# A change to a kernel

A Trainium2 kernel in raw Bass. Each change is traced through the code before it is run; then its result is given, and at the end why.

## The inputs

From the reference program:

~~~python
kernel_name = 'mk_hybrid_d4_jaxref_r8_be2e78'
~~~

The reference program's inputs, by name, type and shape:

~~~text
L0_attn_a_x: float32 [8, 256, 128]
L0_attn_a_in_proj_w: float32 [128, 512]
L0_attn_a_conv_w: float32 [256, 1, 4]
L0_attn_a_conv_b: float32 [256]
L0_attn_a_x_proj_w: float32 [256, 96]
L0_attn_a_dt_proj_w: float32 [64, 256]
L0_attn_a_dt_proj_b: float32 [256]
L0_attn_a_A_log: float32 [256, 16]
L0_attn_a_D: float32 [256]
L0_attn_a_out_proj_w: float32 [256, 128]
L0_attn_b_ln_g: float32 [128]
L0_attn_b_ln_b: float32 [128]
L0_attn_b_Wq: float32 [128, 128]
L0_attn_b_bq: float32 [128]
L0_attn_b_Wk: float32 [128, 128]
L0_attn_b_bk: float32 [128]
L0_attn_b_Wv: float32 [128, 128]
L0_attn_b_bv: float32 [128]
L0_ffn_gate_wi: float32 [128, 512]
L0_ffn_gate_bi: float32 [512]
L0_ffn_gate_wo: float32 [512, 128]
L0_ffn_gate_bo: float32 [128]
L0_ffn_exp_wi: float32 [8, 128, 512]
L0_ffn_exp_bi: float32 [8, 512]
L0_ffn_exp_wo: float32 [8, 512, 128]
L0_ffn_exp_bo: float32 [8, 128]
L1_attn_a_Wq: float32 [1024, 128]
L1_attn_a_bq: float32 [1024]
L1_attn_a_Wk: float32 [1024, 128]
L1_attn_a_bk: float32 [1024]
L1_attn_a_Wv: float32 [1024, 128]
L1_attn_a_bv: float32 [1024]
L1_attn_a_cqw: float32 [1024, 4]
L1_attn_a_cqb: float32 [1024]
L1_attn_a_ckw: float32 [1024, 4]
L1_attn_a_ckb: float32 [1024]
L1_attn_a_cvw: float32 [1024, 4]
L1_attn_a_cvb: float32 [1024]
L1_attn_a_Wo: float32 [128, 1024]
L1_attn_a_bo: float32 [128]
L1_attn_b_q_w: float32 [128, 128]
L1_attn_b_k_w: float32 [128, 128]
L1_attn_b_v_w: float32 [128, 128]
L1_attn_b_b_w: float32 [4, 128]
L1_attn_b_q_cw: float32 [128, 4]
L1_attn_b_k_cw: float32 [128, 4]
L1_attn_b_v_cw: float32 [128, 4]
L1_attn_b_fir_short_w: float32 [4, 32, 5]
L1_attn_b_fir_long_w: float32 [4, 32, 64]
L1_attn_b_mlp1_w: float32 [128, 144]
L1_attn_b_mlp1_b: float32 [128]
L1_attn_b_mlp2_w: float32 [4, 128]
L1_attn_b_mlp2_b: float32 [4]
L1_attn_b_logit_temp: float32 [1]
L1_attn_b_conv_res_logit: float32 [4]
L1_attn_b_norm_w: float32 [32]
L1_attn_b_o_w: float32 [128, 128]
L1_ffn_W_r: float32 [128, 128]
L1_ffn_W_k: float32 [128, 128]
L1_ffn_W_v: float32 [128, 128]
L1_ffn_mu_r: float32 [128]
L1_ffn_mu_k: float32 [128]
L2_attn_a_w_in: float32 [128, 256]
L2_attn_a_b_in: float32 [256]
L2_attn_a_w_gate: float32 [128, 256]
L2_attn_a_b_gate: float32 [256]
L2_attn_a_A: float32 [256, 16, 16]
L2_attn_a_B_ssm: float32 [256, 16]
L2_attn_a_C_ssm: float32 [256, 16]
L2_attn_a_w_out: float32 [256, 128]
L2_attn_a_b_out: float32 [128]
L2_attn_b_weight_qkv: float32 [128, 384]
L2_attn_b_out_w: float32 [128, 128]
L2_attn_b_out_b: float32 [128]
L2_ffn_W: float32 [128, 128]
L2_ffn_b: float32 [128]
L2_ffn_lora_down: float32 [4, 100]
L2_ffn_lora_up: float32 [50, 4]
L2_ffn_down_aux: float32 [100, 128]
L2_ffn_up_aux: float32 [128, 50]
L3_attn_a_W_q: float32 [128, 128]
L3_attn_a_b_q: float32 [128]
L3_attn_a_W_k: float32 [128, 128]
L3_attn_a_b_k: float32 [128]
L3_attn_a_W_v: float32 [128, 128]
L3_attn_a_b_v: float32 [128]
L3_attn_a_W_o: float32 [128, 128]
L3_attn_a_b_o: float32 [128]
L3_attn_b_w_qkv: float32 [384, 128]
L3_attn_b_w_out: float32 [128, 128]
L3_ffn_w1_w: float32 [512, 128]
L3_ffn_w1_s: float32 [512]
L3_ffn_w2_w: float32 [512, 128]
L3_ffn_w2_s: float32 [512]
L3_ffn_h1_w: float32 [512, 512]
L3_ffn_h1_s: float32 [512]
L3_ffn_h2_w: float32 [512, 512]
L3_ffn_h2_s: float32 [512]
L3_ffn_w3_w: float32 [128, 512]
L3_ffn_w3_s: float32 [128]
~~~

## The kernel

This version passes the check below. Parts that the changes do not touch are left out, as marked.

~~~python
from contextlib import ExitStack
import numpy as np
import concourse.bass as bass
from concourse import mybir
F32 = mybir.dt.float32
F16 = mybir.dt.float16
BF16 = mybir.dt.bfloat16
ALU = mybir.AluOpType
ACT = mybir.ActivationFunctionType
X = mybir.AxisListType.X
P = 128
BATCHES = 8
T = 256
SEQS = 2
TOK = SEQS * T
NT = TOK // P
PASSES = BATCHES // SEQS
TPS = T // P
# ... lines 19 to 34 left out
        self.lane, self.ins, self.at = lane, ins, at
    def then_inc(self, signal, by=1):
        self.lane.weave.raised(self.lane, signal, self.ins, by, self.at)
        return self
# ... lines 39 to 46 left out
        self.end = self.STRETCH
# ... lines 48 to 70 left out
        self.blocks = np.zeros((4, 4))
# ... lines 72 to 81 left out
class Lane:
# ... lines 83 to 89 left out
    def wait_ge(self, signal, n):
        return signal, n
    def sent(self, ins, cost, tail):
# ... lines 93 to 95 left out
    def array(self, ins, cost, narrow=False, rows=slice(0, 4), cols=slice(0, 4)):
# ... lines 97 to 99 left out
        end = begin + cost * slow
        if not narrow:
            e.clock.worked(begin, end)
        e.blocks[rows, cols] = end
# ... lines 104 to 106 left out
    def matmul(self, out, lhsT, rhs, **kw):
        n = columns(rhs)
        ins = self.real.matmul(out, lhsT, rhs, **kw)
        cost = max(n / 600, 0.223) if lhsT.dtype == F32 else max(n / 2400, 0.06)
        if "tile_position" not in kw:
            return self.array(ins, cost, n <= 4)
        r, c = kw["tile_position"]
        return self.array(ins, cost, n <= 4, slice(r // 32, (r + lhsT.shape[0] + 31) // 32),
                          slice(c // 32, (c + lhsT.shape[-1] + 31) // 32))
    def transpose(self, out, a, ident):
        return self.array(self.real.transpose(out, a, ident), 0.109)
    def activation(self, out, a, func, **kw):
        table = FUNCTION_SETS.get(func)
        if table is not None and table != self.engine.table:
            self.engine.table = table
            self.engine.free += 1.3
            if table is EXP_AND_LN:
                self.real.preload_act_table_set(EXP_AND_LN)
        return self.sent(self.real.activation(out, a, func, **kw), 0.13 + columns(out) / 1150, 0.14)
# ... lines 126 to 133 left out
    def tensor_tensor(self, out, a, b, op):
        return self.vector(self.real.tensor_tensor(out, a, b, op), columns(out), out, a, b)
# ... lines 136 to 143 left out
    def tensor_copy(self, out, a):
        return self.vector(self.real.tensor_copy(out, a), columns(out), out, a)
# ... lines 146 to 160 left out
class Weave:
# ... lines 162 to 211 left out
    def run(self):
# ... lines 213 to 228 left out
        left = [(l.engine.name, l.rank, l.asked[0].name, l.asked[1], len(l.asked[0].times))
# ... lines 230 to 232 left out
class Stream:
# ... lines 234 to 237 left out
    def ps(self, i):
        return self.m.ps[:, self.bank + i, :]
    def tiles(self, i):
        return self.ps(i).rearrange("p (t n) -> p t n", t=NT)
    def tiled(self, i, n):
        return self.m.ps[:, self.bank + i:self.bank + i + n, :]
class Arena:
    def __init__(self, m, first, size):
        self.m, self.at, self.end = m, first, first + size
    def place(self, shape, dt=F32, name="buf"):
        n = 1
        for d in shape[1:]:
            n *= d
        n *= 4 if dt == F32 else 2
        a = self.m.tensor(name, shape, dt, self.at)
        self.at += (n + 31) // 32 * 32
        assert self.at <= self.end, (name, self.at - self.end)
        return a
    def many(self, **shapes):
        return Named({k: self.place(*((s, F32) if not isinstance(s, tuple) else s), name=k)
                      for k, s in shapes.items()})
class Layer:
# ... lines 260 to 268 left out
    def past(self, lane, names=None):
        chosen = self.signals if names is None else [self.s[n] for n in names.split()]
        self.m.weave.retire(lane, chosen)
# ... lines 272 to 278 left out
def tile(a, t):
    return a[:, t * P:(t + 1) * P]
def tile_of(t):
    return slice(t * P, (t + 1) * P)
# ... lines 283 to 292 left out
def normalize(m, st, L, a, x, tok, moved, bank=0, gamma=None, beta=None, when=None, group=None):
    s = L.s
    b = a.many(stats=[P, NT, 6], moments=[P, NT, 2], shifted=[P, NT], rstd=[P, NT])
    before = st.xs
# ... lines 297 to 327 left out
    def scalar(act):
        yield from root(act)
        yield act.wait_ge(s.turned, NT)
        src = st.ps(bank) if len(moved.shape) == 2 else seqs(st.ps(bank))
# ... lines 332 to 337 left out
def mamba(m, st, x):
    w = m.w
    ED, N, RANK = 2, 16, 64
    L = Layer(m, NORM + "projected copied gated cleared convolved active low_made low_copied stepped pick thrice bc "
              "absolute decayed logged rectified delta rate dx b_spread c_spread c_copied blank decay drive state part "
              "added skipped output projected_out summed")
# ... lines 344 to 348 left out
    first, then = Arena(m, a.at, a.end - a.at), Arena(m, a.at, a.end - a.at)
    c_ = first.many(conv_in=[P, ED, SEQS, 3 + T], soft=[P, ED, TOK], low=[RANK, TOK], bc_rest=[96, TOK],
# ... lines 351 to 519 left out
    return L.run(PE=tensor, ACT=scalar, DVE=vector, POOL=pool)
SELU_ALPHA = 1.6732632423543772848170429916717
SELU_SCALE = 1.0507009873554804934193349852946
def experts(m, st, x):
# ... lines 524 to 527 left out
    RING = 3
    L = Layer(m, NORM + "up grown fell hidden down logits top both share weight scaled combined turned_w "
              "turned_copied bias summed")
# ... lines 531 to 637 left out
    return L.run(PE=tensor, ACT=scalar, DVE=vector)
def linear_attention(m, st, x):
    w = m.w
    H, D = 16, 8
    G = NT * H
    L = Layer(m, NORM + "inner_stats inner_moments inner_shifted inner_rstd inner_centred inner_turned inner_xT "
              "q k v k_bias k_inverse q_bias peak q_low q_exp total q_share kpeak k_exp k_share turned_k turned_q kt qt "
              "v_done mixed mix_done out summed")
# ... lines 646 to 654 left out
    heads = lambda q: q.rearrange("p t (h d) -> p (t h) d", d=D)
    spread = lambda q: q.unsqueeze(2).to_broadcast([P, G, D])
# ... lines 657 to 742 left out
    return L.run(PE=tensor, ACT=scalar, DVE=vector)
def windowed_attention(m, st, x):
    w = m.w
    CT, D = 8, 64
    WINDOW = 64
    NEAR = P + WINDOW
    KEYS = NEAR + P
    TURN = 64
    RING = 2
    L = Layer(m, NORM + "cleared projected copied begun convolved squared fill_q fill_k fill_v root_log root "
              "k_log k_root v_copied cosed sined rotated scaled scores exps mixed sum_log inverse normed out kept "
              "back biased summed")
# ... lines 755 to 757 left out
    b = a.many(conv_in=[P, 2, SEQS, 3 + T], conv=[P, 4, TOK], turned=[P, 2, TOK], qk=[P, 2, 2, TOK],
               square=[P, 2, TOK], k_inv=[P, 2, NT, 2], v=[P, 2, NT, P], probs=[P, RING, 2, KEYS],
# ... lines 760 to 771 left out
    def tensor(pe):
# ... lines 773 to 805 left out
        def score(u):
# ... lines 807 to 812 left out
            qs, ks = b.qk[:, g % 2, 0, :], b.qk[:, g % 2, 1, :]
            for j, h in enumerate(halves):
                pe.matmul(st.ps(2 + j)[:, 0:NEAR], ks[h, at:at + P], qs[h, at:at + NEAR], start=True, stop=False,
                          tile_position=(D * j, 0), skip_group_check=True)
# ... lines 817 to 819 left out
            for j in range(2):
                pe.matmul(st.ps(2 + j)[:, 0:KEYS], m.ident16[:, :], m.far[:, :], start=False, stop=True,
                          skip_group_check=True).then_inc(s.scores)
        def mix(u):
# ... lines 824 to 827 left out
            for bank, left in ((2, lambda t, h: v[:, TPS * q + t, h]), (3, lambda t, h: m.ones[:, :])):
                for j, h in enumerate(halves):
                    pe.matmul(st.ps(bank)[h, 0:NEAR], left(0, h), pr[:, j, 0:NEAR], start=True, stop=False,
                              tile_position=(0, D * j), skip_group_check=True)
                for j, h in enumerate(halves):
                    mm = pe.matmul(st.ps(bank)[h, P:T], left(1, h), pr[:, j, NEAR:KEYS], start=False, stop=True,
                                   tile_position=(0, D * j), skip_group_check=True)
# ... lines 835 to 841 left out
        for g in range(CT):
            more = g + 1 < CT
# ... lines 844 to 862 left out
    def scalar(act):
# ... lines 864 to 885 left out
        def square(g, r):
            k = 3 * g + r
            yield act.wait_ge(s.convolved, 3 * (k + 1))
            if g >= 1:
                yield act.wait_ge((s.scaled, s.fill_k)[r], g)
            act.activation(b.square[:, r, :], b.conv[:, place(k), :], ACT.Square).then_inc(s.squared)
# ... lines 892 to 909 left out
        def exps(u):
            g, q = part(u)
            yield act.wait_ge(s.k_root, g + 1)
            if u >= RING:
                yield act.wait_ge(s.mixed, u - RING + 1)
            for j in range(2):
                yield act.wait_ge(s.scores, 2 * u + j + 1)
                for i, (at, n) in enumerate(((0, NEAR), (NEAR, P))):
                    act.activation(b.probs[:, u % RING, j, at:at + n], st.ps(2 + j)[:, at:at + n], ACT.Exp,
                                   scale=b.k_inv[:, g % 2, TPS * q + i, j:j + 1]).then_inc(s.exps)
# ... lines 920 to 932 left out
        for g in range(CT):
            more = g + 1 < CT
# ... lines 935 to 950 left out
        act.activation(b.oT[:, 0, :], st.ps(0), ACT.Copy).then_inc(s.kept)
    def vector(ve):
# ... lines 953 to 978 left out
        def scale(g):
# ... lines 980 to 982 left out
            ve.tensor_tensor(qk, qk, b.square[:, 0, :], ALU.mult).then_inc(s.scaled)
# ... lines 984 to 996 left out
        for g in range(CT):
            more = g + 1 < CT
# ... lines 999 to 1022 left out
    def sync(sp):
        H = TURN // 2
        for g in range(CT):
            for r in range(2):
# ... lines 1027 to 1030 left out
                src, dst = b.conv[:, place(k), :], b.turned[:, r, :]
                for at in range(0, P, H):
                    to = at + H if at % TURN == 0 else at - H
                    sp.dma_start(dst[to:to + H, :], src[at:at + H, :]).then_inc(turns[r], 16)
    st.xs += 1
    return L.run(PE=tensor, ACT=scalar, DVE=vector, POOL=pool, SP=sync)
def channel_mix(m, st, x):
    w = m.w
    L = Layer(m, NORM + "cleared rest part mixed r k relued squared gated v y summed")
# ... lines 1040 to 1063 left out
    def tensor(pe):
# ... lines 1065 to 1072 left out
        yield pe.wait_ge(s.squared, 1)
# ... lines 1074 to 1076 left out
    def scalar(act):
# ... lines 1078 to 1081 left out
        act.activation(b.k[:, :], b.k[:, :], ACT.Square).then_inc(s.squared)
# ... lines 1083 to 1085 left out
    return L.run(PE=tensor, ACT=scalar, DVE=vector)
def delta_rule(m, st, x):
    w = m.w
    H, D, CH = 4, 32, 32
    LONG, SHORT = 64, 5
    PAD = LONG - 1
    PER = P // CH
    BY_PE, BY_VECTOR = 16, 30
    RING = 3
    LEVELS = 5
    S = 4
# ... lines 1097 to 1104 stand in the diff
    s = L.s
    a = Arena(m, st.first, st.size)
    n_ = normalize(m, st, L, a, x, st.tok[:, :, :], st.xT[:, :])
    xT = st.xT
    o = a.many(src=[P, 4, NT, P])
    mark = a.at
    b = a.many(v_in=[P, SEQS, PAD + T], long=[P, TOK], k=[P, NT, P], qn=[P, TOK], kn=[P, TOK], kbn=[P, TOK], beta=[P, G])
    first, then, last = (Arena(m, a.at, a.end - a.at) for _ in range(3))
# ... lines 1113 to 1131 stand in the diff
        yield pe.wait_ge(s.xT, 1)
        for r in range(3):
            pe.matmul(st.ps(r), tile(w.d_wqkv, r), xT[:, :], start=True, stop=True).then_inc(s.projected)
        for t in range(NT):
            mm = pe.matmul(st.ps(3)[:, H * t:H * t + H], tile(xT, t), w.d_wb, start=True, stop=True)
        mm.then_inc(s.beta_made)
        for r in range(2):
            yield pe.wait_ge(s.active, r + 1)
            for t in range(NT):
                mm = pe.transpose(st.tiles(r)[:, t, :], tile(c.conv[:, r, :], t), m.ident)
            mm.then_inc(s.turned_qk)
        yield pe.wait_ge(s.v_active, 1)
        for t in range(NT):
            at = PAD + (t % TPS) * P
            mm = pe.transpose(st.tiles(2)[:, t, :], b.v_in[:, t // TPS, at:at + P], m.ident)
        mm.then_inc(s.turned_v)
        yield pe.wait_ge(s.beta_open, 1)
        for i in range(BY_PE):
            yield pe.wait_ge(s.scaled, i + 1)
            pe.matmul(st.ps(3), c.scaled[:, i % RING, :], b.v_in[:, :, i:i + T], start=(i == 0),
                      stop=(i == BY_PE - 1)).then_inc(s.filtered)
            if i == BY_PE // 2:
                yield pe.wait_ge(s.taken, 2)
                yield pe.wait_ge(s.taken_v, 1)
                for r in range(3):
                    if r < 2:
                        yield pe.wait_ge(s.normed, r + 1)
                    else:
# ... lines 1160 to 1167 stand in the diff
        for t in range(NT):
            mm = pe.transpose(st.tiles(0)[:, t, :], tile(c.short, t), m.ident)
        mm.then_inc(s.turned_f)
        yield pe.wait_ge(s.taken_f, 1)
        yield pe.wait_ge(s.taken_again, 3)
# ... lines 1173 to 1236 stand in the diff
            for q in range(SEQS):
                at = q * T + i * CH
                yield pe.wait_ge(s.state, SEQS * i + q + 1)
                pe.matmul(st.ps(2 + q)[r, 256:256 + P], f.wT[:, at:at + CH], f.state[:, q, :], start=True, stop=True,
                          tile_position=(0, CH * (i % PER)), skip_group_check=True)
                pe.matmul(st.ps(2 + q)[r, P * (i // PER):P * (i // PER) + P], b.qn[:, at:at + CH], f.state[:, q, :],
                          start=True, stop=True, tile_position=(0, CH * (i % PER)), skip_group_check=True
                          ).then_inc(s.qs)
            for q in range(SEQS):
                t = q * TPS + i // PER
                yield pe.wait_ge(s.adj, SEQS * i + q + 1)
                if i == CHUNKS - 1:
                    continue
                pe.matmul(st.ps(q)[:, 0:P], b.k[r, t, :], f.adj[r, t, :], start=(i == 0), stop=True,
# ... lines 1251 to 1259 stand in the diff
        for r in range(3):
            yield act.wait_ge(s.projected, r + 1)
            act.activation(c.conv_in[:, r, :, 3:], seqs(st.ps(r)), ACT.Copy).then_inc(s.copied)
        yield act.wait_ge(s.cleared, 2)
        for r in range(3):
            yield act.wait_ge(s.convolved, 4 * (r + 1))
            if r < 2:
                act.activation(c.conv[:, r, :], c.conv[:, r, :], ACT.Silu).then_inc(s.active)
            else:
                act.activation(b.v_in[:, :, PAD:], seqs(c.conv[:, r, :]), ACT.Silu).then_inc(s.v_active)
        yield act.wait_ge(s.beta_made, 1)
        act.activation(b.beta[:, :], st.ps(3)[:, 0:G], ACT.Sigmoid).then_inc(s.beta_open)
        for r in range(2):
            yield act.wait_ge(s.turned_qk, r + 1)
            act.activation((c.q, b.k)[r][:, :, :], st.tiles(r), ACT.Copy).then_inc(s.taken)
        yield act.wait_ge(s.turned_v, 1)
        act.activation(o.src[:, 3, :, :], st.tiles(2), ACT.Copy).then_inc(s.taken_v)
        for r in range(2):
            yield act.wait_ge(s.taken, r + 1)
            act.activation(c.square[:, r, :, :], (c.q, b.k)[r][:, :, :], ACT.Square).then_inc(s.squared)
# ... lines 1280 to 1284 left out
        for i in range(BY_PE):
            if i >= RING:
                yield act.wait_ge(s.filtered, i - RING + 1)
            act.activation(c.scaled[:, i % RING, :], m.ident, ACT.Copy, scale=w.d_long[:, i:i + 1]
                           ).then_inc(s.scaled)
            if i == BY_PE // 2 + RING:
                for r, out in enumerate((b.qn, b.kn, b.kbn)):
                    yield act.wait_ge(s.turned_again, r + 1)
# ... lines 1293 to 1312 stand in the diff
        yield act.wait_ge(s.turned_f, 1)
        for k in range(LONG - BY_VECTOR):
            if k >= RING:
                yield act.wait_ge(s.long, k - RING + 1)
            act.activation(e.product[:, k % RING, :, :], b.v_in[:, :, BY_VECTOR + k:BY_VECTOR + k + T], ACT.Copy,
                           scale=w.d_long[:, BY_VECTOR + k:BY_VECTOR + k + 1]).then_inc(s.product)
    def vector(ve):
        yield from n_.vector(ve)
# ... lines 1321 to 1325 left out
        for r in range(3):
            yield ve.wait_ge(s.copied, r + 1)
# ... lines 1328 to 1332 left out
        yield ve.wait_ge(s.beta_open, 1)
        ve.tensor_scalar(b.beta[:, :], b.beta[:, :], 1e-6, None, ALU.max).then_inc(s.beta)
        for r in range(2):
            yield ve.wait_ge(s.squared, r + 1)
            ve.tensor_reduce(c.norm[:, G * r:G * r + G], grouped(c.square[:, r, :, :]), X, ALU.add).then_inc(s.sums)
        yield ve.wait_ge(s.v_active, 1)
        def fir(out, taps, n, signal, begin, end):
            step = Steps(signal)
            o_ = seqs(out)
            for i in range(begin, end):
                v_ = b.v_in[:, :, PAD - n + 1 + i:PAD - n + 1 + i + T]
                if i == begin:
                    yield step(ve.tensor_scalar(o_, v_, taps[:, i:i + 1], None, ALU.mult))
# ... lines 1346 to 1364 stand in the diff
        yield ve.wait_ge(s.kb, 1)
        yield ve.wait_ge(s.placed, 1)
# ... lines 1367 to 1405 stand in the diff
        for i in range(CHUNKS):
            r = slice(CH * (i % PER), CH * (i % PER) + CH)
            for q in range(SEQS):
                t = q * TPS + i // PER
                yield ve.wait_ge(s.qs, SEQS * i + q + 1)
                ve.tensor_tensor(grouped1(f.adj[r, t, :]), grouped1(e.y[r, t, 0, :]),
                                 grouped1(st.ps(2 + q)[r, 256:256 + P]), ALU.subtract).then_inc(s.adj)
            if i == CHUNKS - 1:
                continue
            for q in range(SEQS):
                yield ve.wait_ge(s.gain, SEQS * i + q + 1)
                ve.tensor_tensor(f.state[:, q, :], st.ps(q)[:, 0:P], w.heads32, ALU.mult).then_inc(s.state)
        yield ve.wait_ge(s.mixed, 1)
        yield ve.wait_ge(s.qs_kept, SEQS)
        ve.tensor_tensor(o.src[:, 2, :, :], f.qs[:, :, :], st.tiles(0), ALU.add).then_inc(s.out)
        yield from gate.vector(ve)
    def pool(po):
        yield from n_.pool(po)
        long = seqs(b.long[:, :])
        for k in range(LONG - BY_VECTOR):
            yield po.wait_ge(s.product, k + 1)
            if k:
                yield po.wait_ge(s.long, k)
            po.tensor_tensor(long, long, e.product[:, k % RING, :, :], ALU.add).then_inc(s.long)
    gate = gate_sources(m, st, x, L, o, Arena(m, mark, a.end - mark), H, D)
    st.xs += 1
    return L.run(PE=tensor, ACT=scalar, ACT_2=products, DVE=vector, POOL=pool)
def gate_sources(m, st, x, L, o, a, H, D):
    w = m.w
    s = L.s
    G = NT * H
    S = 4
# ... lines 1438 to 1441 left out
    src = o.src[:, :, :, :].rearrange("p s t (h d) -> p s (t h) d", d=D)
# ... lines 1443 to 1445 left out
    def vector(ve):
        yield ve.wait_ge(m.load["rows"], 16)
        yield ve.wait_ge(s.out, 1)
        yield ve.wait_ge(s.taken_f, 1)
        yield ve.wait_ge(s.long_kept, 1)
        mean = b.mean[:, :, :].rearrange("p s g -> p (s g)")
        ve.tensor_reduce(mean, groups_, X, ALU.add).then_inc(s.mean)
        ve.tensor_reduce(stat(2), src, X, ALU.add, apply_absolute_value=True).then_inc(s.size)
# ... lines 1454 to 1459 left out
        ve.tensor_tensor(all_(b.centred[:, :, :, :]), groups_,
                         mean.unsqueeze(2).to_broadcast([P, S * G, D]), ALU.subtract).then_inc(s.middled)
        yield ve.wait_ge(s.sq0, 1)
        ve.tensor_reduce(stat(3), b.square[:, :, :, :], X, ALU.add).then_inc(s.l2_in)
# ... lines 1464 to 1468 left out
        ve.tensor_tensor(b.logit[:, :, :], st.ps(0)[:, 0:G * S].rearrange("p (g s) -> p g s", s=S),
                         w.mlp2_b.unsqueeze(1).to_broadcast([P, G, S]), ALU.add).then_inc(s.logit)
# ... lines 1471 to 1489 left out
        yield step(ve.tensor_tensor(residual, residual, m.keep[:, :].unsqueeze(1).to_broadcast([P, NT, H]), ALU.add))
        for k in range(S):
            ve.tensor_tensor(b.centred[:, k, :, :], src[:, k, :, :],
                             b.logit[:, :, k].unsqueeze(2).to_broadcast([P, G, D]), ALU.mult).then_inc(s.product_s)
# ... lines 1494 to 1502 left out
        ve.tensor_scalar(b.sq[:, :], b.sq[:, :], 1.0 / D, 1e-5, ALU.mult, ALU.add).then_inc(s.orms)
        yield ve.wait_ge(s.oroot, 2)
        step = Steps(s.normed_o)
        yield step(ve.tensor_tensor(b.mixed[:, :, :], b.mixed[:, :, :],
                                    b.rms[:, :].unsqueeze(2).to_broadcast([P, G, D]), ALU.mult))
        ve.tensor_tensor(b.mixed[:, :, :], b.mixed[:, :, :], w.norm_w.unsqueeze(1).to_broadcast([P, G, D]),
                         ALU.mult).then_inc(s.normed_o)
        yield ve.wait_ge(s.out_o, 1)
        ve.tensor_tensor(x, x, st.tiles(2), ALU.add).then_inc(st.x_done)
    def scalar(act):
        yield act.wait_ge(s.out, 1)
        act.activation(b.square[:, :, :, :], src, ACT.Square).then_inc(s.sq0)
        yield act.wait_ge(s.middled, 1)
        act.activation(b.centred[:, :, :, :], b.centred[:, :, :, :], ACT.Square).then_inc(s.sq1)
        yield act.wait_ge(s.l2_in, 1)
        act.activation(stat(3), stat(3), ACT.Sqrt).then_inc(s.l2)
        yield act.wait_ge(s.stat_turned, 1)
        act.activation(b.statT[:, :], st.ps(0)[0:H * S * S, :], ACT.Copy).then_inc(s.stat_copied)
        for h in range(H):
            yield act.wait_ge(s.up, h + 1)
            act.activation(hidden[:, h, :], st.ps((h + 1) % 4), ACT.Gelu_apprx_tanh, bias=w.mlp1_b
                           ).then_inc(s.hidden)
# ... lines 1525 to 1533 left out
        act.activation(b.oT[:, :], st.ps(1), ACT.Copy).then_inc(s.ocopied)
# ... lines 1535 to 1571 left out
CH = 2 * P
def ready(m):
    w = m.w
    L = Layer(m, "")
# ... lines 1576 to 1593 left out
    return L.run(DVE=vector, ACT=scalar)
def prepare(m, a):
    w = m.w
    CT, N, S = 2, 16, 16
    PART, PARTS = 4, 4
    L = Layer(m, "step ahead stored zeros")
    s = L.s
    b = a.many(filter=[P, CT, T], power=[P, 2, CT, N, N], ahead=[P, CT, S, N], back=[P, CT, S, N],
               product=[P, S, N, N], terms=[P, CT, N, N])
    A = w.s_A.rearrange("p (c n k) -> p c n k", c=CT, n=N)
    def vector(ve):
        yield ve.wait_ge(m.load["l2p"], 16)
        step = Steps(s.step)
        src = A
        for i in range(4):
# ... lines 1609 to 1616 left out
            src = b.power[:, i % 2, :, :, :]
# ... lines 1618 to 1631 left out
        ve.memset(b.product[:, 0, :, :], 0.0).then_inc(s.zeros)
# ... lines 1633 to 1650 left out
    return L.run(DVE=vector, POOL=pool, SP=sync)
# ... lines 1652 to 1654 left out
def project_channels(m, st, x, k):
    w = m.w
    L = Layer(m, NORM + "flipped kept_back u gate u_kept logit gated")
# ... lines 1658 to 1665 left out
    half = lambda bank: st.ps(bank).rearrange("p (h c) -> p h c", h=TPS)
# ... lines 1667 to 1683 left out
    def scalar(act):
        yield from n_.scalar(act)
        yield act.wait_ge(s.flipped, 1)
        act.activation(b.back[:, :], st.ps(1), ACT.Copy).then_inc(s.kept_back)
# ... lines 1688 to 1691 left out
    def vector(ve):
        yield from n_.vector(ve)
        yield ve.wait_ge(m.load["rows"], 16)
        for q in range(SEQS):
            yield ve.wait_ge(s.gate, q + 1)
            ve.tensor_tensor(b.logit[:, q, :, :], half(2 + q), bias(1), ALU.add).then_inc(s.logit)
        yield ve.wait_ge(*m.channels_free)
        for q in range(SEQS):
            yield ve.wait_ge(s.u, q + 1)
            ve.tensor_tensor(cells(o.u, q), half(q), bias(0), ALU.add).then_inc(m.us)
    return L.run(PE=tensor, ACT=scalar, DVE=vector)
def state_space(m, st, every):
    w = m.w
    L = Layer(m, "used gated turned kept out biased")
# ... lines 1706 to 1709 left out
    WIDE = 24
# ... lines 1711 to 1713 left out
    before = st.xs
# ... lines 1715 to 1766 left out
    def vector(ve):
# ... lines 1768 to 1771 left out
        for k in range(BANKS):
            end = min(WIDE * (k + 1), CH)
# ... lines 1774 to 1782 left out
    return L.run(SP=sync, PE=tensor, ACT=scalar, DVE=vector)
def widen(m):
    w = m.w
    RANK, DD, UD = 4, 100, 50
    L = Layer(m, "low low_kept")
    s = L.s
    low = m.low
    ps = lambda k: m.ps[:, k, :]
# ... lines 1791 to 1808 left out
    return L.run(PE=tensor, ACT=scalar, DVE=vector)
def low_rank_linear(m, st, x):
    L = Layer(m, NORM + "out biased summed")
# ... lines 1812 to 1829 left out
    return L.run(PE=tensor, ACT=n_.scalar, DVE=vector)
# ... lines 1831 to 1834 left out
    L = Layer(m, NORM + "x16 made low part whole q_scaled scores peak exps inverse share turned_p turned_kept "
              "y y_kept out biased summed")
# ... lines 1837 to 1937 left out
    return L.run(PE=tensor, ACT=scalar, DVE=vector)
# ... lines 1939 to 1942 left out
def small_heads(m, st, x, w_qkv, w_out, bias, out_bias, rotary, group):
    H, D, W = 16, 8, 32
# ... lines 1945 to 1947 left out
    KEYS = P + T
    L = Layer(m, NORM + "projected kept blank placed rotated v turned_k k_kept turned_q q_kept scores peak top turned_t "
              "t_kept scores_t exps mixed mixed_kept oturned inverse normed yturned okept out biased")
# ... lines 1951 to 1955 left out
    first, then = Arena(m, a.at, a.end - a.at), Arena(m, a.at, a.end - a.at)
# ... lines 1957 to 1961 left out
    def tensor(pe):
# ... lines 1963 to 1982 left out
        for u in range(UNITS):
# ... lines 1984 to 1987 left out
            for j in range(HG):
                r = slice(W * j, W * j + W)
                pe.matmul(st.ps(j)[:, 0:P], b.qT[r, g, at:at + P], b.kT[r, g, at:at + P], start=True, stop=False,
                          tile_position=(W * j, 0), skip_group_check=True)
# ... lines 1992 to 2008 left out
        for u in range(UNITS):
# ... lines 2010 to 2013 left out
            for j in range(HG):
                r = slice(W * j, W * j + W)
                pe.matmul(st.ps(j)[:, 0:T], b.kT[r, g, at:at + P], b.qT[r, g, at:at + T], start=True, stop=False,
                          tile_position=(W * j, 0), skip_group_check=True)
# ... lines 2018 to 2033 left out
            for j in range(HG):
                mm = pe.matmul(st.ps(0)[W * j:W * j + W, P:T], b.wide_v[:, TPS * q + 1, HG * g + j, :],
                               pr[:, j, T:KEYS], start=False, stop=True, tile_position=(0, W * j),
                               skip_group_check=True)
# ... lines 2038 to 2089 left out
    def vector(ve):
# ... lines 2091 to 2099 left out
        wide = (b.wide_q, c.wide_k)
# ... lines 2101 to 2117 left out
        else:
            heads = c.qkv[:, :, :].rearrange("p t (h d) -> p t h d", d=D)
# ... lines 2120 to 2151 left out
    return L.run(PE=tensor, ACT=scalar, DVE=vector, POOL=pool)
# ... lines 2153 to 2155 left out
    L = Layer(m, NORM + "one two silu first h1 second h2 third out y")
# ... lines 2157 to 2171 left out
        for weights, src, ready, made, k in ((w.g_h1, b.a, s.first, s.h1, 0), (w.g_h2, b.b, s.second, s.h2, 1)):
# ... lines 2173 to 2195 left out
        for k, (src, made, done) in enumerate(((b.b, s.h1, s.second), (b.c, s.h2, s.third))):
# ... lines 2197 to 2213 left out
    return L.run(PE=tensor, ACT=scalar, DVE=vector)
# ... lines 2215 to 2219 left out
RING_SIZE = SLOTS * WINDOWS * T * 4
# ... lines 2221 to 2233 left out
        at = 0
# ... lines 2235 to 2245 left out
        m.ps = ctx.enter_context(nc.psum_tensor("ps", [P, 8, BANK], F32))
        m.lags = nc.dram_tensor("lags", [2 * P, LAGS], F32, kind="Internal").ap()
        build(m)
def build(m):
# ... lines 2250 to 2253 left out
    block = low.at
# ... lines 2255 to 2272 left out
    m.ident, m.heads8, m.tiny_q = m.w.ident, m.w.heads8, m.w.tiny_q
    m.ident16, m.after, m.far, m.ones = keep.ident16, keep.after, keep.far, keep.ones
    m.low, m.wide, m.w16, m.cool, m.keep = keep.low, keep.wide, keep.w16, keep.cool, keep.keep
# ... lines 2276 to 2284 left out
    A = Stream(m, "a", 0, first_a, size)
    B = Stream(m, "b", 4, first_b, size)
    for st, pair in ((A, keep.stream_a), (B, keep.stream_b)):
        st.two, st.xT = pair, pair[:, 1, :]
        st.tok = pair[:, 0, :].rearrange("p (t n) -> p t n", t=NT)
# ... lines 2290 to 2292 left out
    for st in streams:
        st.windowed = 0
        st.turns, st.turned, st.x_in = [Signal(f"{st.name}_turn_{r}") for r in range(2)], 0, x_in
# ... lines 2296 to 2306 left out
    for st, pairs in ((A, (0, 2)), (B, (1, 3))):
# ... lines 2308 to 2310 left out
    for st in streams:
# ... lines 2312 to 2314 left out
    half = RING_SIZE // 2 // 32 * 32
# ... lines 2316 to 2318 left out
    for st, pairs in ((A, (0, 2)), (B, (1, 3))):
        st.late_size = st.size
# ... lines 2321 to 2323 left out
    def first_loads(sp):
        order = ("const", "masks", "l0a", "rows", "ffn", "l0b", "l1a", "l1f", "l1b")
        for group in order:
            src = m.a[group]
            if group == "rows":
                src = src.to_broadcast([P, src.shape[1]])
            sp.dma_start(held[group][:, :], src).then_inc(m.load[group], 16)
# ... lines 2331 to 2334 left out
        for st in streams:
# ... lines 2336 to 2349 left out
    def constants(po):
# ... lines 2351 to 2355 left out
        po.tensor_copy(m.ident16[:, :], m.ident).then_inc(m.made_16)
# ... lines 2357 to 2361 left out
    for rank, st in enumerate(streams):
# ... lines 2363 to 2374 left out
def hide(hidden):
    import numpy as _np
    return _np.where(hidden, -1e30, 0.0).astype(_np.float32)
def groups(v):
    import numpy as _np
    col = lambda a: chunks(a.reshape(-1, 1))
    g = {}
    eye = _np.eye(128, dtype=_np.float32)
    g["const"] = {"ident": eye, "flip": eye[::-1].copy(),
                  "heads8": _np.kron(_np.eye(16, dtype=_np.float32), _np.ones((8, 8), _np.float32))}
    at = _np.arange(128)
    rates = (1.0 / 10000.0 ** (_np.arange(0, 64, 2, dtype=_np.float32) / _np.float32(64))).astype(_np.float32)
    angle = (_np.arange(256, dtype=_np.float32)[None, :] * rates[at % 32][:, None]).astype(_np.float64)
    turn = _np.where(at % 64 < 32, -1.0, 1.0)
    near = _np.arange(192)[None, :] - at[:, None]
    far = hide((near < 0) | (near >= 64))
    g["const"].update({
        "heads64": _np.kron(_np.eye(2, dtype=_np.float32), _np.ones((64, 64), _np.float32)),
        "cosine": _np.cos(angle).astype(_np.float32), "sine": (turn[:, None] * _np.sin(angle)).astype(_np.float32),
        "tiny": _np.full((128, 1), 1e-12, _np.float32),
        "tiny_q": _np.full((128, 1), 64e-12, _np.float32)})
    chunk = at // 32
# ... lines 2397 to 2405 stand in the diff
    g["const"].update({
        "rope": _np.concatenate([_np.cos(angle), _np.sin(angle)], axis=1).astype(_np.float32)})
    g["masks"] = {"after": hide(at[None, :] > at[:, None]), "far": _np.concatenate([far, far[:, 0:128]], axis=1)}
    n = "L0_attn_a_"
    g["l0a"] = {"in_proj": v[n + "in_proj_w"], "conv_w": chunks(v[n + "conv_w"][:, 0, :]),
                "conv_b": col(v[n + "conv_b"]), "x_proj": chunks(v[n + "x_proj_w"]),
                "dt_proj": v[n + "dt_proj_w"], "dt_bias": col(v[n + "dt_proj_b"]), "A_log": chunks(v[n + "A_log"]),
                "D": col(v[n + "D"]), "out_proj": chunks(v[n + "out_proj_w"])}
# ... lines 2414 to 2417 left out
    g["ffn"] = {"ffn_wi": wi, "ffn_wo": chunks(wo), "ffn_bi": col(bi), "exp_bo": v[n + "exp_bo"]}
    n = "L0_attn_b_"
    g["l0b"] = {"ln_g": col(v[n + "ln_g"]), "ln_b": col(v[n + "ln_b"]), "l0_wq": v[n + "Wq"].T,
                "l0_wk": v[n + "Wk"].T, "l0_wv": v[n + "Wv"].T, "l0_bk": col(v[n + "bk"])}
# ... lines 2422 to 2424 left out
    g["l1a"] = {"l1_wqkv": _np.concatenate([v[n + "Wq"].T, v[n + "Wk"].T, v[n + "Wv"].T], axis=1),
                "l1_bqkv": col(_np.concatenate([v[n + "bq"], v[n + "bk"], v[n + "bv"]])), "l1_taps": chunks(taps),
# ... lines 2427 to 2503 left out
~~~

## The check

Each version is built for the chip and then run in the instruction-level simulator with its race detector on. The run must end, and the outputs must be finite and agree with the reference within bounds. A version can fail by a data race, a semaphore race, a deadlock, NaN or inf, wrong values, a read of memory that it has not written, or a refusal by the build. The simulator fills memory that was never written with NaN and refuses most reads of bytes that still belong to an earlier tile.

## Change 1, to the kernel above

~~~diff
--- before.py
+++ after.py
@@ -1097,8 +1097,8 @@
     G = NT * H
     L = Layer(m, NORM + "projected copied cleared convolved active v_active beta_made beta_open beta shorts longs scaled "
               "filtered turned_qk turned_v taken taken_v squared sums shifted_n root normed kb turned_again taken_again "
-              "turned_f taken_f placed low_kept high_kept mix applied added squaredT squaredT_kept squared_n squared_kept "
-              "product long attended mix_kept "
+              "turned_f taken_f placed placed_k masked mix applied added squares squares_kept "
+              "product long "
               "w_turned long_turned long_kept wT_kept ws adj qs gain state mixed qs_kept out "
               "mean mean_kept size sq0 middled sq1 l2_in l2 var stat_turned stat_copied up hidden "
               "down logit low exps floored product_s mix_s osq orms oroot normed_o oturned ocopied out_o summed")
@@ -1113,19 +1113,24 @@
     c = first.many(conv_in=[P, 3, SEQS, 3 + T], conv=[P, 3, TOK], square=[P, 2, NT, P], q=[P, NT, P],
                    scaled=[P, RING, P], norm=[P, 2 * G], shifted=[P, 2 * G], root=[P, 2 * G])
     c.short = c.conv[:, 2, :]
-    e = then.many(y=[P, NT, 2, P])
+    e = then.many(y_even=[P, G, 2 * D])
     mark_y = then.at
-    e.update(then.many(yn=[P, 2, H, 2 * D + P], nT=[P, 2, H, P], product=[P, RING, SEQS, T]))
-    last = Arena(m, mark_y, a.end - mark_y)
-    f = last.many(mixT=[P, NT, H, P], wT=[P, TOK], adj=[P, NT, P], state=[P, SEQS, P],
-                  qs=[P, NT, P])
+    e.update(then.many(y_odd=[P, G, 2 * D]))
+    mark_n = then.at
+    e.update(then.many(n_even=[P, NT, 2, P], n_odd=[P, NT, 2, P], product=[P, RING, SEQS, T]))
+    e.update(Arena(m, mark_y, a.end - mark_y).many(y=[P, NT, 2, P]))
+    e.update(Arena(m, mark_n + 4352, a.end - mark_n - 4352).many(kb=[P, NT, P]))
+    f = Arena(m, mark_n, a.end - mark_n).many(wT=[P, TOK], adj=[P, NT, P], state=[P, SEQS, P], qs=[P, NT, P])
+    y, n = (e.y_even, e.y_odd), (e.n_even, e.n_odd)
+    mixT = b.kbn[:, :].rearrange("p (t n) -> p t n", t=NT)
     grouped = lambda q: q.rearrange("p t (h d) -> p (t h) d", d=D)
     grouped1 = lambda q: q.rearrange("p (h d) -> p h d", d=D)
-    spread = lambda q: q.unsqueeze(1).to_broadcast([P, H, P])
-    split = lambda q: q.rearrange("p w (h d) -> p w h d", d=D)
-    ends = split(st.ps(3)[:, 0:2 * P].rearrange("p (w n) -> p w n", w=2))
-    in_order = lambda q: q.rearrange("p h (w d) -> p w h d", w=2)
-    heads_in = lambda col, n: st.tiled(0, H)[:, :, col:col + n]
+    beta = b.beta[:, :].unsqueeze(2).to_broadcast([P, G, D])
+    of_pair = lambda q: slice(TPS * q, TPS * q + TPS)
+    by_head = lambda q: q.rearrange("p t (h c) -> p t h c", h=H)
+    by_bank = lambda k: st.tiled(0, H)[:, :, P * k:P * k + P].rearrange("p h (t c) -> p t h c", t=NT)
+    mask = lambda q: q.unsqueeze(1).unsqueeze(1).to_broadcast([P, NT, H, CH])
+    block = lambda k: slice(CH * k, CH * k + CH)
     def tensor(pe):
         yield from n_.tensor(pe)
         yield pe.wait_ge(m.load["l1b"], 16)
@@ -1160,8 +1165,7 @@
                         yield pe.wait_ge(s.kb, 1)
                         yield pe.wait_ge(s.placed, 1)
                     for t in range(NT):
-                        tokens = (c.q[:, t, :], b.k[:, t, :], e.y[:, t, 1, :])[r]
-                        mm = pe.transpose(st.tiles(r)[:, t, :], tokens, m.ident)
+                        mm = pe.transpose(st.tiles(r)[:, t, :], (c.q, b.k, e.kb)[r][:, t, :], m.ident)
                     mm.then_inc(s.turned_again)
         yield pe.wait_ge(s.shorts, SHORT)
         yield pe.wait_ge(s.taken_again, 1)
@@ -1173,64 +1177,46 @@
         yield pe.wait_ge(s.longs, BY_VECTOR - BY_PE + 1)
         L.past(pe, "projected beta_made turned turned_v filtered turned_again turned_f")
         for t in range(NT):
-            if t:
-                yield pe.wait_ge(s.added, LEVELS * t)
-                yield pe.wait_ge(s.squaredT_kept, (LEVELS - 1) * t)
-            for k, (left, right) in enumerate(((b.kbn, b.kn), (b.kn, b.kbn))):
+            for k, (left, right) in enumerate(((b.kbn, b.kn), (b.kn, b.kbn), (b.kn, b.qn))):
+                for c_ in range(PER):
+                    at = slice(P * t + CH * c_, P * t + CH * c_ + CH)
+                    for h in range(H):
+                        r = slice(D * h, D * h + D)
+                        mm = pe.matmul(st.ps(h)[block(c_), P * k + CH * t:P * k + CH * t + CH], left[r, at], right[r, at],
+                                       start=True, stop=True, tile_position=(D * h, CH * c_), skip_group_check=True)
+        mm.then_inc(s.mix)
+        def blocks(q, out, left, right):
+            for t in range(TPS * q, TPS * q + TPS):
                 for h in range(H):
-                    r = slice(D * h, D * h + D)
-                    mm = pe.matmul(st.ps(h)[:, k * P:(k + 1) * P], left[r, tile_of(t)], right[r, tile_of(t)],
-                                   start=(k == 0), stop=True, tile_position=(D * h, 0), skip_group_check=True)
-            mm.then_inc(s.mix)
-            for i in range(LEVELS):
-                k = LEVELS * t + i
-                more = i < LEVELS - 2
+                    for c_ in range(PER):
+                        mm = pe.matmul(out(t - TPS * q, h)[block(c_), :], left(t, h)[block(c_), :],
+                                       right(t, h)[block(c_), :], start=True, stop=True,
+                                       tile_position=(CH * c_, CH * c_), skip_group_check=True)
+            return mm
+        for i in range(LEVELS):
+            y_, n_of = y[i % 2], lambda k: lambda t, h: n[i % 2][:, t, k, block(h)]
+            for q in range(SEQS):
+                square = lambda k: lambda t, h: st.tiles(2 * q + 1)[:, 2 * t + k, block(h)]
                 if i == 0:
                     yield pe.wait_ge(s.placed, 1)
-                    yield pe.wait_ge(s.kb, 1)
-                    yield pe.wait_ge(s.low_kept, t + 1)
-                    yield pe.wait_ge(s.high_kept, t + 1)
+                    yield pe.wait_ge(s.placed_k, 1)
+                    yield pe.wait_ge(s.masked, 3)
                 else:
-                    yield pe.wait_ge(s.squaredT_kept, (LEVELS - 1) * t + i)
-                    yield pe.wait_ge(s.added, k)
-                    if i < LEVELS - 1:
-                        yield pe.wait_ge(s.squared_kept, (LEVELS - 2) * t + i)
-                yn, nT = e.yn[:, i % 2, :, :], e.nT[:, i % 2, :, :]
-                wide = 2 * D + P if more else 2 * D
-                for h in range(H):
-                    out = st.ps(h // 2)[:, (h % 2) * 192:(h % 2) * 192 + wide]
-                    if i == 0:
-                        pe.matmul(ends[:, :, h, :], nT[:, h, :], split(e.y[:, t, :, :])[:, :, h, :], start=True, stop=True)
-                        mm = pe.matmul(out[:, 2 * D:], nT[:, h, :], yn[:, h, 2 * D:], start=True, stop=True)
-                    elif i < LEVELS - 1:
-                        mm = pe.matmul(out, nT[:, h, :], yn[:, h, 0:wide], start=True, stop=True)
-                    else:
-                        mm = pe.matmul(ends[:, :, h, :], nT[:, h, :], yn[:, h, 0:wide].rearrange("p (w d) -> p w d", w=2),
-                                       start=True, stop=True)
-                mm.then_inc(s.applied)
+                    yield pe.wait_ge(s.squares_kept, SEQS * (i - 1) + q + 1)
+                if i < LEVELS - 2:
+                    blocks(q, square(0), n_of(1), n_of(0))
                 if i < LEVELS - 1:
-                    for h in range(H):
-                        mm = pe.matmul(st.tiles(2)[:, h, :], yn[:, h, 2 * D:2 * D + P], nT[:, h, :],
-                                       start=True, stop=True)
-                    mm.then_inc(s.squaredT)
-        yield pe.wait_ge(s.added, LEVELS * NT)
-        yield pe.wait_ge(s.squaredT_kept, (LEVELS - 1) * NT)
-        for t in range(NT):
-            for h in range(H):
-                r = slice(D * h, D * h + D)
-                mm = pe.matmul(st.tiles(h)[:, t, :], b.kn[r, tile_of(t)], b.qn[r, tile_of(t)],
-                               start=True, stop=True, tile_position=(D * h, 0))
-        mm.then_inc(s.attended)
-        yield pe.wait_ge(s.mix_kept, H)
-        for t in range(NT):
-            mm = pe.transpose(st.tiles(0)[:, t, :], e.y[:, t, 1, :], m.ident)
+                    blocks(q, square(1), n_of(0), n_of(1)).then_inc(s.squares)
+                if i:
+                    yield pe.wait_ge(s.added, SEQS * (i - 1) + q + 1)
+                blocks(q, lambda t, h: st.ps(2 * q)[:, 2 * D * (H * t + h):2 * D * (H * t + h + 1)], n_of(1),
+                       lambda t, h: y_[:, H * t + h, :]).then_inc(s.applied)
+        yield pe.wait_ge(s.added, LEVELS * SEQS)
+        yield pe.wait_ge(s.squares_kept, (LEVELS - 1) * SEQS)
+        for t in range(NT):
+            mm = pe.transpose(st.tiles(1)[:, t, :], e.y[:, t, 1, :], m.ident)
         mm.then_inc(s.w_turned)
-        yield pe.wait_ge(s.long, LONG - BY_VECTOR)
-        for t in range(NT):
-            mm = pe.transpose(st.tiles(1)[:, t, :], tile(b.long, t), m.ident)
-        mm.then_inc(s.long_turned)
         yield pe.wait_ge(s.wT_kept, 1)
-        yield pe.wait_ge(s.long_kept, 1)
         CHUNKS = T // CH
         for i in range(CHUNKS):
             r = slice(CH * (i % PER), CH * (i % PER) + CH)
@@ -1251,9 +1237,15 @@
                           tile_position=(CH * (i % PER), 0), skip_group_check=True).then_inc(s.gain)
         for t in range(NT):
             for h in range(H):
-                mm = pe.matmul(st.tiles(0)[:, t, D * h:D * h + D], f.mixT[:, t, h, :],
-                               f.adj[:, t, D * h:D * h + D], start=True, stop=True)
+                for c_ in range(PER):
+                    mm = pe.matmul(st.tiles(0)[block(c_), t, block(h)], mixT[block(c_), t, block(h)],
+                                   f.adj[block(c_), t, block(h)], start=True, stop=True,
+                                   tile_position=(CH * c_, CH * c_), skip_group_check=True)
         mm.then_inc(s.mixed)
+        yield pe.wait_ge(s.long, LONG - BY_VECTOR)
+        for t in range(NT):
+            mm = pe.transpose(st.tiles(1)[:, t, :], tile(b.long, t), m.ident)
+        mm.then_inc(s.long_turned)
         yield from gate.tensor(pe)
     def scalar(act):
         yield from n_.scalar(act)
@@ -1293,20 +1285,25 @@
                     act.activation(out[:, :], st.ps(r), ACT.Copy).then_inc(s.taken_again)
         yield act.wait_ge(s.turned_f, 1)
         act.activation(o.src[:, 0, :, :], st.tiles(0), ACT.Copy).then_inc(s.taken_f)
-        L.past(act, "copied active v_active beta_open taken taken_v squared scaled taken_again taken_f")
-        for t in range(NT):
-            for i in range(LEVELS - 1):
-                yield act.wait_ge(s.squaredT, (LEVELS - 1) * t + i + 1)
-                act.activation(e.nT[:, (i + 1) % 2, :, :], st.tiles(2), ACT.Copy).then_inc(s.squaredT_kept)
+        yield act.wait_ge(s.kb, 1)
+        act.activation(y[0][:, :, D:2 * D], grouped(e.kb[:, :, :]), ACT.Copy).then_inc(s.placed_k)
+        L.past(act, "copied active v_active beta_open taken taken_v squared scaled taken_again taken_f placed_k")
+        for i in range(LEVELS - 1):
+            k = 0 if i < LEVELS - 2 else 1
+            for q in range(SEQS):
+                yield act.wait_ge(s.squares, SEQS * i + q + 1)
+                act.activation(n[(i + 1) % 2][:, of_pair(q), k:, :],
+                               st.ps(2 * q + 1).rearrange("p (t k c) -> p t k c", t=TPS, k=2)[:, :, k:, :], ACT.Copy
+                               ).then_inc(s.squares_kept)
         yield act.wait_ge(s.w_turned, 1)
-        act.activation(f.wT[:, :], st.ps(0), ACT.Copy).then_inc(s.wT_kept)
-        yield act.wait_ge(s.long_turned, 1)
-        act.activation(o.src[:, 1, :, :], st.tiles(1), ACT.Copy).then_inc(s.long_kept)
+        act.activation(f.wT[:, :], st.ps(1), ACT.Copy).then_inc(s.wT_kept)
         yield act.wait_ge(s.qs, SEQS * (T // CH))
         yield act.wait_ge(s.adj, SEQS * (T // CH))
         for q in range(SEQS):
             act.activation(f.qs[:, q * TPS:(q + 1) * TPS, :], st.tiles(2 + q)[:, 0:TPS, :], ACT.Copy
                            ).then_inc(s.qs_kept)
+        yield act.wait_ge(s.long_turned, 1)
+        act.activation(o.src[:, 1, :, :], st.tiles(1), ACT.Copy).then_inc(s.long_kept)
         yield from gate.scalar(act)
     def products(act):
         yield act.wait_ge(s.longs, BY_VECTOR - BY_PE + 1)
@@ -1346,19 +1343,16 @@
                 else:
                     yield step(ve.scalar_tensor_tensor(o_, v_, taps[:, i:i + 1], o_, ALU.mult, ALU.add))
         yield from fir(c.short, w.d_short, SHORT, s.shorts, 0, SHORT)
-        placed = lambda k: e.y[:, :, k, :].rearrange("p t (h d) -> p t h d", d=D)
-        by_head = lambda q: q.rearrange("p t (h d) -> p t h d", d=D)
-        beta = b.beta[:, :].rearrange("p (t h) -> p t h", h=H).unsqueeze(3).to_broadcast([P, NT, H, D])
         yield ve.wait_ge(s.beta, 1)
         yield ve.wait_ge(s.turned_v, 1)
-        ve.tensor_tensor(placed(0), by_head(st.tiles(2)), beta, ALU.mult).then_inc(s.placed)
+        ve.tensor_tensor(y[0][:, :, 0:D], grouped(st.tiles(2)), beta, ALU.mult).then_inc(s.placed)
         yield ve.wait_ge(s.root, 1)
         for r in range(2):
             qk = grouped((c.q, b.k)[r][:, :, :])
             ve.tensor_tensor(qk, qk, c.root[:, G * r:G * r + G].unsqueeze(2).to_broadcast([P, G, D]), ALU.mult
                              ).then_inc(s.normed)
         yield ve.wait_ge(s.normed, 2)
-        ve.tensor_tensor(placed(1), by_head(b.k[:, :, :]), beta, ALU.mult).then_inc(s.kb)
+        ve.tensor_tensor(grouped(e.kb[:, :, :]), grouped(b.k[:, :, :]), beta, ALU.mult).then_inc(s.kb)
         yield from fir(b.long[:, :], w.d_long, LONG, s.longs, BY_PE, BY_VECTOR)
         yield ve.wait_ge(s.filtered, BY_PE)
         ve.tensor_tensor(b.long[:, :], b.long[:, :], st.ps(3), ALU.add).then_inc(s.longs)
@@ -1367,39 +1361,30 @@
         yield ve.wait_ge(s.turned_f, 1)
         yield ve.wait_ge(s.turned_again, 3)
         L.past(ve, "cleared convolved beta sums shorts normed kb longs")
-        for t in range(NT):
-            if t:
-                yield ve.wait_ge(s.applied, LEVELS * t)
-                yield ve.wait_ge(s.added, LEVELS * t)
-                yield ve.wait_ge(s.squaredT, (LEVELS - 1) * t)
-            yield ve.wait_ge(s.mix, t + 1)
-            ve.tensor_tensor(e.yn[:, 0, :, 2 * D:], heads_in(0, P), spread(w.minus_low), ALU.mult).then_inc(s.low_kept)
-            ve.tensor_tensor(e.nT[:, 0, :, :], heads_in(P, P), spread(w.minus_high), ALU.mult).then_inc(s.high_kept)
-            for i in range(LEVELS):
-                k = LEVELS * t + i
-                yield ve.wait_ge(s.applied, k + 1)
-                if i:
-                    yield ve.wait_ge(s.added, k)
-                two = st.tiled(0, 2)[:, :, 0:384].rearrange("p b (h n) -> p b h n", h=2)
-                half = lambda q: q.rearrange("p (b h) n -> p b h n", b=2)
-                src, dst = e.yn[:, i % 2, :, 0:2 * D], e.yn[:, (i + 1) % 2, :, 0:2 * D]
-                if i < LEVELS - 2:
-                    if i >= 1:
-                        yield ve.wait_ge(s.squaredT, (LEVELS - 1) * t + i)
-                    ve.tensor_copy(half(e.yn[:, (i + 1) % 2, :, 2 * D:]), two[:, :, :, 2 * D:]).then_inc(s.squared_kept)
+        yield ve.wait_ge(s.mix, 1)
+        for k, (out, kept) in enumerate(((by_head(n[0][:, :, 0, :]), w.minus_low), (by_head(n[0][:, :, 1, :]), w.minus_high),
+                                         (by_head(mixT), w.upto))):
+            ve.tensor_tensor(out, by_bank(k), mask(kept), ALU.mult).then_inc(s.masked)
+        for i in range(LEVELS):
+            for q in range(SEQS):
+                yield ve.wait_ge(s.applied, SEQS * i + q + 1)
                 if i == 0:
-                    ve.tensor_tensor(in_order(dst), split(e.y[:, t, :, :]), ends, ALU.add).then_inc(s.added)
-                elif i < LEVELS - 1:
-                    ve.tensor_tensor(half(dst), half(src), two[:, :, :, 0:2 * D], ALU.add).then_inc(s.added)
+                    yield ve.wait_ge(s.placed, 1)
+                    yield ve.wait_ge(s.placed_k, 1)
                 else:
-                    ve.tensor_tensor(split(e.y[:, t, :, :]), in_order(src), ends, ALU.add).then_inc(s.added)
-        yield ve.wait_ge(s.added, LEVELS * NT)
-        L.past(ve, "placed low_kept high_kept squared_kept added")
-        yield ve.wait_ge(s.long, LONG - BY_VECTOR)
-        yield ve.wait_ge(s.attended, 1)
-        for h in range(H):
-            ve.tensor_tensor(f.mixT[:, :, h, :], st.tiles(h), w.upto.unsqueeze(1).to_broadcast([P, NT, P]), ALU.mult
-                             ).then_inc(s.mix_kept)
+                    yield ve.wait_ge(s.added, SEQS * (i - 1) + q + 1)
+                of = slice(G // 2 * q, G // 2 * q + G // 2)
+                src, out = y[i % 2][:, of, :], st.ps(2 * q).rearrange("p (g d) -> p g d", d=2 * D)
+                if i < LEVELS - 1:
+                    ve.tensor_tensor(y[(i + 1) % 2][:, of, :], src, out, ALU.add).then_inc(s.added)
+                else:
+                    for t in range(TPS):
+                        heads = lambda a_: a_[:, H * t:H * t + H, :].rearrange("p h (w d) -> p w h d", w=2)
+                        sent = ve.tensor_tensor(e.y[:, TPS * q + t, :, :].rearrange("p w (h d) -> p w h d", d=D),
+                                                heads(src), heads(out), ALU.add)
+                    sent.then_inc(s.added)
+        yield ve.wait_ge(s.added, LEVELS * SEQS)
+        L.past(ve, "placed masked added")
         for q in range(SEQS):
             ve.memset(f.state[:, q, :], 0.0).then_inc(s.state)
         CHUNKS = T // CH
@@ -2397,9 +2382,9 @@
     same = chunk[:, None] == chunk[None, :]
     g["const"].update({
         "heads32": same.astype(_np.float32),
-        "minus_low": -(same & (at[:, None] > at[None, :])).astype(_np.float32),
-        "minus_high": -(same & (at[:, None] < at[None, :])).astype(_np.float32),
-        "upto": (same & (at[:, None] <= at[None, :])).astype(_np.float32)})
+        "minus_low": -(at[:, None] % 32 > at[None, 0:32]).astype(_np.float32),
+        "minus_high": -(at[:, None] % 32 < at[None, 0:32]).astype(_np.float32),
+        "upto": (at[:, None] % 32 <= at[None, 0:32]).astype(_np.float32)})
     theta = (1.0 / 10000.0 ** (_np.arange(4, dtype=_np.float32) / _np.float32(4))).astype(_np.float32)
     times = (_np.arange(4)[None, :] % 2 * 128 + at[:, None]).astype(_np.float32)
     angle = (times[:, :, None] * theta[None, None, :]).astype(_np.float64).reshape(128, 16)
~~~

### Trace

1. Hunks in order.
 - Signal list: drops low_kept, high_kept, squaredT, squaredT_kept, squared_n, squared_kept, attended and mix_kept; adds placed_k, masked, squares and squares_kept.
 - Buffers: y_even, y_odd, n_even, n_odd and product in one arena; e.y, kb and f placed by offset over them; mixT becomes a view of b.kbn.
 - PE: transposes e.kb instead of e.y; new block mix into banks 0 to 3; level loop over pairs; wT transposed through bank 1; block `mixed`; transposes of b.long moved after `mixed`.
 - ACT: placed_k copy; squares_kept loop; wT from bank 1; `long_kept` moved after the qs_kept copies.
 - DVE: placed, kb, three masked products and the level additions rewritten; the wait on s.long is gone.
 - Constants: masks become [128, 32].

2. Layout, in bytes from the start of `then` (G = 16, D = 32). y_even is 0–4096, y_odd 4096–8192, n_even 8192–12288, n_odd 12288–16384, product 16384–22528. e.y is 4096–8192, over y_odd. kb is 12544–14592, inside n_odd. f.wT is 8192–10240, adj to 12288, state to 13312, qs to 15360. In `first`, conv_in ends at 6240 after padding, conv at 12384, square at 16480, q at 18528, scaled at 20064 and root at 20448. So kb misses c.short (10336–12384) and c.q, and lies over c.square. The end grows from 20480 to 22528; `st.size` is left out, so no total can be formed.

3. Is c.square still read when kb is written? Its reader is the `sums` reduction on DVE. The kb write waits `s.normed, 2`, which follows `s.root`. The printed chain does not show how root is made, but root is made from the sums, so the reads are over.

4. Can n_odd overwrite kb too early? kb is read by the third PE transpose and by ACT's placed_k copy. PE waits `s.placed_k, 1` before the first `squares`, and ACT writes n[1] only after `s.squares`. Both reads precede the write.

5. Mix. Output is `st.ps(h)[block(c_), P*k+CH*t ...]`, columns 0 to 383 of bank h. Row tile h always has its own bank h, so no two row tiles share a bank. DVE masks after `s.mix, 1`, and the third mask overwrites b.kbn after PE has read it. by_bank gives [P, 4, 4, 32], matching by_head and the broadcast mask.

6. Levels, i = 0, q = 0. PE waits placed, placed_k and masked 3. square(0) is N·N and square(1) is its transpose, in bank 1; applied goes to bank 0. The row tiles share a bank in different quadrants; the Trainium skill's PSUM page reports two different engines on different quadrants of one bank running clean, and of row tiles that those in the same quadrant collide. Each c_ has its own 32 partitions.

7. Middle trip, i = 2, q = 1. PE waits squares_kept 2·1+1+1 = 4, then added 4. ACT at i = 2 writes n[1], last read by PE at i = 1, and it waits squares 6, which is issued behind those matmuls; matmuls complete in order. DVE writes y[1] after applied 6. PE read y[1] at i = 1, earlier in its order.

8. Last trips. i = 3 makes only square(1), and ACT copies only k = 1 into n[0]. i = 4 reads n[0] k = 1. DVE writes e.y over y_odd: for q = 0 that is bytes 4096–6144, exactly y_odd's q = 0 half, released by added 7 and applied 9. For q = 1 it is the other half, after added 8. The two halves match.

9. After the levels, wT goes over n_even after `w_turned`, which follows added 10. f.state goes over n_odd after added 10. Bank 1 carries wT until wT_kept, then the gain group, whose i = 0 matmul starts afresh. All later accesses are ordered by printed waits.

10. The moved block on PE: `s.long`, four transposes of b.long into bank 1, `long_turned`. The last gain into bank 1 is i = 6, read by DVE as state, and PE waited for that state at i = 7. Bank 1 is free.

11. The moved block on ACT: after the two qs_kept copies come
`yield act.wait_ge(s.long_turned, 1)`
`act.activation(o.src[:, 1, :, :], st.tiles(1), ACT.Copy).then_inc(s.long_kept)`
`yield from gate.scalar(act)`.
gate.scalar begins `yield act.wait_ge(s.out, 1)` and then `act.activation(b.square[:, :, :, :], src, ACT.Square)`. `src` is the whole of o.src, source 1 included. Does `s.out` cover the write of o.src[:, 1]?

12. s.out is raised by DVE after `s.mixed, 1` and `s.qs_kept, SEQS`. Both are now raised by instructions that precede long_kept: mixed is ahead of the long transposes on PE, and qs_kept is ahead of long_kept on ACT. So out can already be 1 when ACT issues the copy, and the Square follows immediately, reading 2 KiB per partition that the copy is still writing. In the version before, long_kept preceded qs_kept on ACT, so out stood behind it. That chain is cut.

13. Does program order on ACT close it? The Trainium skill's VectorE page says that a same-engine read-after-write is treated as needing a semaphore, and it measures stale reads of a ScalarE accumulator output without one. The kernel acts so on this lane: `yield act.wait_ge(s.taken, r + 1)` stands before the Square of q and k, although ACT wrote them. gate.vector waits `s.long_kept, 1`, but that is DVE and does not cover ACT. gate.scalar's opening lines are printed without a gap and hold no such wait. Weave's body is left out; the printed Lane.wait_ge only hands on the waits written.

14. gate.vector's other reads stand: taken_f and long_kept are both waited. ACT's write into gate's arena comes after long_turned, so b.long has been read. The new PSUM operands of ScalarE and VectorE are fp32, which is legal.

15. Weighing. The level loop and the overlays close. The one open pair is ACT's long_kept write of o.src[:, 1] and ACT's Square read of src, with no completion wait between them, on every schedule. The forecast is a data race on SBUF. Lesser risks are the unprinted arena size and a detector that accepts same-engine order.

Verdict before the run: it fails with a data race (chance of passing: 10 in 100).

### Result

The version failed with a data race.

~~~text
RaceCondition: Single-core race (core 0)
READ(src_135_183) without proper synchronization with prior op WRITE(src_135_183) which is Activation instruction #901, but this READ is only synchronized with Activation instructions through #900.
Prior Instruction I-11519 : ACT Activation wait:S[sem_77]>=86 out=[dt.float32@src_135_183_set+512:[[2048, 128], [1, 512]]] in=[dt.float32@ps_set+512:[[4096, 128], [1, 512]], 0, 1, 0] func=ActivationFunctionType.Copy  update:S[sem_102]++1
Current Instruction I-11536 : ACT Activation wait:S[sem_68]>=19 out=[dt.float32@square_164_212_set:[[2048, 128], [1, 2048]]] in=[dt.float32@src_135_183_set:[[2048, 128], [1, 2048]], 0, 1, 0] func=ActivationFunctionType.Square  update:S[sem_110]++1
~~~

## Trying a fix

Steps 11 to 13 found it. Prior I-11519, #901, is the `long_kept` copy into `o.src[:, 1]` at offset 512. Current I-11536 is the gate's Square over all 2048 elements, synchronized through #900 only. The Square needs a wait on `s.long_kept`.

~~~diff
--- before.py
+++ after.py
@@ -1497,4 +1497,5 @@
     def scalar(act):
         yield act.wait_ge(s.out, 1)
+        yield act.wait_ge(s.long_kept, 1)
         act.activation(b.square[:, :, :, :], src, ACT.Square).then_inc(s.sq0)
         yield act.wait_ge(s.middled, 1)
~~~

The wait orders the Square behind the copy and, through `long_turned`, behind the PE reads of `b.long`, which the gate's arena may overlay. The copy stands earlier on the same lane and depends on nothing in the gate, so no deadlock follows. `gate.vector` already waits for the same count. What remains is a fault hidden behind this one, such as a wrong value or an unprinted gate line that relied on the old order. Chance of passing: 87 in 100.

The patched version failed with a data race.

~~~text
PsumBankConflict: PSUM bank conflict (core 0): PE WRITE(ps) and the earlier Activation READ(ps) both use PSUM bank 1, partitions 0-31, and nothing orders them: the earlier instruction is Activation instruction #901 and engine PE is only synchronized with Activation instructions through #900. Two engines may not access one 2048-byte PSUM bank within the same 32-partition quadrant at the same time, reads included and whether or not their bytes overlap (here partitions 0-127 on Activation and 0-127 on PE): the bank is one single-ported RAM per partition and the hardware does not arbitrate. On trn2 the NEFF runs to completion and NRT reports TRAINIUM_NC_ERROR_TYPE_PSUM_COLLISION (NRT_EXEC_COMPLETED_WITH_ERR, code 1004), a colliding read can return corrupted data and a colliding Activation or DVE write is mostly dropped; measured for every pairing of a PE write, an Activation read or write and a DVE read or write in one block, clean across quadrants and across banks. Order the two with a semaphore wait, or put them on different banks. (neuron-cc's scheduler fences such pairs, in a pass co
~~~

### A second try, on top of the first

The first fault is gone, and a second one that it hid now shows: the same copy also lacks an order against PE. The message, cut at its end, names an earlier Activation READ of bank 1, #901, and a PE WRITE; PE is synchronized through #900 only. #901 is the `long_kept` copy, which reads `st.tiles(1)`. PE transposes `b.long` into bank 1, raises `long_turned` and goes straight to `gate.tensor`. The change deleted PE's `yield pe.wait_ge(s.long_kept, 1)` and put nothing after the moved transposes. The write is likely an unprinted gate matmul, perhaps an early one for `st.ps((h + 1) % 4)`, which starts at bank 1. Its wait must precede every gate write, so it belongs before `yield from gate.tensor(pe)`. The first patch orders only ACT and stays.

~~~diff
--- before.py
+++ after.py
@@ -1247,4 +1247,5 @@
             mm = pe.transpose(st.tiles(1)[:, t, :], tile(b.long, t), m.ident)
         mm.then_inc(s.long_turned)
+        yield pe.wait_ge(s.long_kept, 1)
         yield from gate.tensor(pe)
     def scalar(act):
~~~

PE again knows of the copy before the gate, as it did before the change. On ACT the copy follows both `qs_kept` copies, so the wait also covers their reads of banks 2 and 3. It cannot deadlock: the copy needs `long_turned`, raised just before, and `qs` and `adj`, complete earlier. The remaining risk is an unprinted gate access to bank 0 beside DVE's `out`, or a wrong value from the new masks. Chance of passing: 87 in 100.

The patched version passed the check.

The run confirms both waits together; it was not run on a chip. The PE wait was not run alone, but nothing in it orders the Square. The patch cures both faults and keeps the change. The second cause guesses at the left-out `gate.tensor`. The PE wait must precede the writes to bank 1.

## Why change 1 failed

Two orders were missing. On ACT, issue order is not completion: a read needs a wait or an explicit drain that covers the write, and by the first message this read is only synchronized through #900. Before the change, PE waited for `long_kept` ahead of the chunk loop, so `qs`, `mixed`, `qs_kept` and `out` all came behind the copy. The copy also stood ahead of the `qs_kept` copies on ACT, and coverage of ACT is counted as a prefix, so a wait behind `qs_kept` covered it too.

For PSUM, two engines may not use one bank in the same quadrant at once, reads included; the second message states it, and so does the Trainium skill's PSUM page. The PE wait that the change removed had put every later PE write to bank 1, the gate's included, behind this copy.

Harm on a chip from the first pair is unclear. The VectorE page measures stale same-engine reads, but for ScalarE only an accumulator output used as scale, and this Square reads 512 other elements before it reaches the copied ones. The second pair collides if the two overlap in time: a colliding read mostly gets wrong data, and the run ends with an error.

The trace in hindsight. Steps 11 to 13 decided the first fault. Step 12 holds in "long_kept preceded qs_kept on ACT, so out stood behind it". There was a second link, PE's removed `yield pe.wait_ge(s.long_kept, 1)` before the chunk loop, which the trace never noted, and its loss is part of the second fault.

Step 9 is false in "All later accesses are ordered by printed waits": the Square's read of source 1 is not. Step 15 is false in "The one open pair": ACT's read of bank 1 and a later PE write there were open too. Step 10 asks whether bank 1 is free before the moved transposes, not whether it is free again after them.

The byte offsets and semaphore counts of steps 2, 7 and 8 recount correctly.

The runs settle two doubts: the build accepted the arena size, and the detector does not accept issue order on ACT without a wait or an explicit drain that covers the write. The pass of the patched version bears out the level loop and the overlays under this check. Step 3 rested on the unprinted making of root, step 13 partly on Weave's unseen body. `gate.tensor`'s writes were left unexamined.

To carry over. When a block that raises a semaphore is moved later, list each removed wait on that semaphore and each wait on a signal that used to be raised behind the block. Then check that every reader of the moved write, on the writer's own engine too, and every later access by another engine to the same quadrants of the PSUM bank that the block reads, is still ordered behind the block, by a wait of its own, through a chain of waits or, on the writer's own engine, by an explicit drain.
